# A change to a kernel

A Trainium2 kernel in raw Bass. Each change is traced through the code before it is run; then its result is given, and at the end why.

## The inputs

From the reference program:

~~~python
kernel_name = 'mk_prb_d1_jaxref_r8_58298f'
_drawn_inputs = setup_inputs
def setup_inputs(seed: int=0):
    np.random.seed(seed)
    _w = jnp.asarray
    def _L0_attn_setup():
        import jax, jax.numpy as jnp
        import numpy as np
        N_HEAD = 16
        key = jax.random.key(seed)
        k1, k2, k3, k4, k5 = jax.random.split(key, 5)
        B, T, C = (8, 256, 128)
        hs = C // N_HEAD
        return {'ids': jax.random.normal(k1, (B, T, C), dtype=jnp.float32), 'qkv_w': jax.random.normal(k2, (3 * hs, C), dtype=jnp.float32) * C ** (-0.5), 'qkv_b': jax.random.normal(k3, (3 * hs,), dtype=jnp.float32) * 0.02, 'proj_w': jax.random.normal(k4, (C, C), dtype=jnp.float32) * C ** (-0.5), 'proj_b': jax.random.normal(k5, (C,), dtype=jnp.float32) * 0.02}
    _L0_attn_in = _L0_attn_setup()
    def _L0_ffn_setup():
        import jax, jax.numpy as jnp
        import numpy as np
        B, T, D, FF, E, TOP_K = (4, 256, 128, 512, 8, 2)
        key = jax.random.key(seed)
        k0, k1, k2, k3 = jax.random.split(key, 4)
        x = jax.random.normal(k0, (B, T, D), dtype=jnp.float32)
        router_w = jax.random.normal(k1, (E, D), dtype=jnp.float32) * D ** (-0.5)
        w1 = jax.random.normal(k2, (E, D, FF), dtype=jnp.float32) * D ** (-0.5)
        w2 = jax.random.normal(k3, (E, FF, D), dtype=jnp.float32) * FF ** (-0.5)
        return {'x': x, 'router_w': router_w, 'w1': w1, 'w2': w2}
    _L0_ffn_in = _L0_ffn_setup()
    _d = {'L0_attn_ids': _L0_attn_in['ids'], 'L0_attn_qkv_w': _L0_attn_in['qkv_w'], 'L0_attn_qkv_b': _L0_attn_in['qkv_b'], 'L0_attn_proj_w': _L0_attn_in['proj_w'], 'L0_attn_proj_b': _L0_attn_in['proj_b'], 'L0_ffn_router_w': _L0_ffn_in['router_w'], 'L0_ffn_w1': _L0_ffn_in['w1'], 'L0_ffn_w2': _L0_ffn_in['w2']}
    _x0 = _d['L0_attn_ids']
    _d['L0_attn_ids'] = jax.random.normal(jax.random.fold_in(jax.random.key(seed), 1), (16, 256, 128), dtype=_x0.dtype)
    del _x0
    return _d
def setup_inputs(seed=0):
    import zlib
    import numpy as np
    out = dict(_drawn_inputs(seed))
    spreads = {}
    factors = {'L0_attn_proj_b': 198.065,
     'L0_ffn_router_w': 8.0,
     'L0_ffn_w1': 7.826,
     'L0_ffn_w2': 7.146,
     'L0_attn_qkv_b': 2.726}
    for name, (base, spread) in spreads.items():
        noise = np.random.default_rng([zlib.crc32(name.encode()), seed]).standard_normal(out[name].shape)
        drawn = base * np.exp(spread * noise) if base else spread * noise
        out[name] = jnp.asarray(drawn.astype(out[name].dtype))
    for name, factor in factors.items():
        out[name] = (out[name] * factor).astype(out[name].dtype)
    return out
~~~

## The kernel

This version passes the check below.

~~~python
from contextlib import ExitStack
import concourse.bass as bass
from concourse import mybir
ALU = mybir.AluOpType
ACT = mybir.ActivationFunctionType
AX = mybir.AxisListType
F32 = mybir.dt.float32
BF16 = mybir.dt.bfloat16
I32 = mybir.dt.int32
U32 = mybir.dt.uint32
P = 128
EPS = 1e-5
FILL = -3.0e38
class Steps:
    def __init__(self, engine, semaphore):
        self.engine, self.semaphore, self.count, self.base = engine, semaphore, 0, 0
    def end(self, instruction):
        instruction.then_inc(self.semaphore, 1)
        self.count += 1
    def settle(self):
        self.engine.wait_ge(self.semaphore, self.base + self.count)
def layer_program(nc, ids, qkv_w, qkv_b, proj_w, proj_b, router_w, w1, w2, out):
    B, T, D = ids.shape
    HS = qkv_w.shape[0] // 3
    NH = D // HS
    KROW, VROW, RROW = 32, 64, 72
    ROWS = RROW + router_w.shape[0]
    E, _, FF = w1.shape
    N = B * T
    NT = N // P
    TG = 4
    NG = NT // TG
    ITEMS = 2 * NT
    CT = ITEMS // E
    HALF = 512
    HT = HALF // P
    PLACES = 2 * N // P
    EARLY = 2 * CT
    RAMP = 16
    FC = FF // P
    BT = T // P
    PAIRS = B // 2
    assert D == P and T == 2 * P and NG == E and PAIRS == NG and B == 2 * E and CT * P == 2 * HALF and HS == 8 and E == 8
    x_rows = ids.rearrange("b t d -> (b t) d").rearrange("(i p) d -> p i d", p=P)
    out_rows = out.rearrange("b t d -> (b t) d").rearrange("(i p) d -> p i d", p=P)
    xn_dram = nc.dram_tensor("xn_scratch", [N, D], F32).ap()
    xn_rows = xn_dram.rearrange("(i p) d -> p i d", p=P)
    y_dram = nc.dram_tensor("y_scratch", [2 * N, D], F32).ap()
    y_rows = y_dram.rearrange("(k i p) d -> p k i d", k=2, p=P)
    w1_rows = w1.rearrange("e d f -> d e f")
    w2_rows = w2.rearrange("e (c p) d -> p e c d", p=P)
    with ExitStack() as ctx:
        def sb(name, shape, dt=F32):
            return ctx.enter_context(nc.sbuf_tensor(name, shape, dt))
        def sem(name):
            return ctx.enter_context(nc.semaphore(name))
        bank = [ctx.enter_context(nc.psum_tensor(f"bank{n}", [P, 512], F32)) for n in range(8)]
        turn_ps, mid_ps, y_ps, back_ps = bank[0:2], bank[2:4], bank[4:6], bank[6:8]
        x_all = sb("x_all", [P, NT, D])
        base = sb("base", [P, NT, D])
        qkv_t = sb("qkv_t", [P, N])
        logits = sb("logits", [P, NT, E])
        stats = sb("stats", [P, 2, TG, 6])
        mv = sb("mv", [P, 2, TG, 2])
        eps = sb("eps", [P, TG])
        var_eps = sb("var_eps", [P, 2, TG])
        power = sb("power", [P, TG])
        rstd = sb("rstd", [P, 2, TG])
        xn = sb("xn", [P, 2, TG, D])
        xn_t = sb("xn_t", [P, 2, TG * P])
        w_in = sb("w_in", [P, D])
        w_in_t = sb("w_in_t", [P, P])
        in_bias = sb("in_bias", [P, 1])
        proj_in = sb("proj_in", [P, D])
        proj_sum = sb("proj_sum", [P, HS])
        proj_t = sb("proj_t", [P, D])
        out_bias = sb("out_bias", [P, D])
        ident = sb("ident", [P, P])
        not_before = sb("not_before", [P, P], BF16)
        ones = sb("ones", [P, P], BF16)
        lane = sb("lane", [P, 1])
        item_tile = sb("item_tile", [P, ITEMS], BF16)
        prefer = sb("prefer", [P, E])
        best = sb("best", [P, 2, NT])
        hit = sb("hit", [P, 2, NT, E])
        hit_rank = sb("hit_rank", [P, NT])
        choice = sb("choice", [P, 2, NT, E])
        rest = sb("rest", [P, NT, E])
        chosen = sb("chosen", [P, E * NT], BF16)
        through = sb("through", [P, E * NT])
        place = sb("place", [P, E * NT])
        zeros = sb("zeros", [P, E * NT])
        pos = sb("pos", [P, ITEMS])
        pos_i = sb("pos_i", [P, ITEMS], I32)
        lo_i = sb("lo_i", [P, ITEMS], I32)
        hi_i = sb("hi_i", [P, ITEMS], I32)
        lo = sb("lo", [P, ITEMS], BF16)
        hi = sb("hi", [P, ITEMS], BF16)
        late = sb("late", [P, 2 * NT * D])
        y_in = late[:].rearrange("p (k i d) -> p k i d", k=2, i=NT)
        ramp = late[:, 0:P * ITEMS // 2].bitcast(BF16).rearrange("p (h j) -> p h j", j=ITEMS)
        lo_hot = late[:, P * ITEMS // 2:P * ITEMS].bitcast(BF16).rearrange("p (h j) -> p h j", j=ITEMS)
        hi_hot = sb("hi_hot", [P, PLACES, ITEMS], BF16)
        hi_val = sb("hi_val", [P, 2, PLACES, ITEMS], BF16)
        part = sb("part", [P, 2, PLACES])
        item = sb("item", [P, PLACES])
        second = sb("second", [P, PLACES])
        item_u = sb("item_u", [P, PLACES], U32)
        token_u = sb("token_u", [P, PLACES], U32)
        gap = sb("gap", [P, NT])
        weight = sb("weight", [P, 2, NT])
        wsum = sb("wsum", [P, NT])
        w1_s = [sb(f"w1_s{s}", [P, FF]) for s in range(2)]
        w2_s = [sb(f"w2_s{s}", [P, FC, D]) for s in range(2)]
        token_s = [sb(f"token_s{s}", [P, CT], U32) for s in range(2)]
        item_s = [sb(f"item_s{s}", [P, CT], U32) for s in range(2)]
        rows_s = [sb(f"rows_s{s}", [P, CT, D]) for s in range(2)]
        rows_t = sb("rows_t", [P, 2, HALF])
        mid = sb("mid", [P, FC, HALF])
        y_t = sb("y_t", [P, 2, HALF])
        y_s = [sb(f"y_s{s}", [P, CT, D]) for s in range(2)]
        k_s = [sb(f"k_s{s}", [P, 2 * T]) for s in range(2)]
        v_s = [sb(f"v_s{s}", [P, 2 * T]) for s in range(2)]
        vp_s = [sb(f"vp_s{s}", [P, 2 * BT, D]) for s in range(2)]
        wei_s = [[sb(f"wei_s{s}{a}", [P, 3 * P]) for a in range(2)] for s in range(2)]
        x_in = [sem(f"x_in{g}") for g in range(NG)]
        x_ready = sem("x_ready")
        w_in_zero = sem("w_in_zero")
        bias_zero = sem("bias_zero")
        w_in_in = sem("w_in_in")
        small_in = sem("small_in")
        proj_loaded = sem("proj_loaded")
        consts = sem("consts")
        pool_step = sem("pool_step")
        dve_step = sem("dve_step")
        held = sem("held")
        held_pe = sem("held_pe")
        mv_ready = sem("mv_ready")
        var_ready = sem("var_ready")
        rstd_ready = sem("rstd_ready")
        xn_ready = sem("xn_ready")
        xn_stored = [sem(f"xn_stored{s}") for s in range(2)]
        w_in_turned = sem("w_in_turned")
        w_in_ready = sem("w_in_ready")
        proj_summed = sem("proj_summed")
        proj_turned = sem("proj_turned")
        proj_ready = sem("proj_ready")
        xn_turned = sem("xn_turned")
        xn_t_ready = sem("xn_t_ready")
        logits_done = sem("logits_done")
        logits_ready = sem("logits_ready")
        qkv_done = sem("qkv_done")
        qkv_ready = sem("qkv_ready")
        kv_in = [sem(f"kv_in{s}") for s in range(2)]
        chosen_ready = sem("chosen_ready")
        counted = sem("counted")
        gap_ready = sem("gap_ready")
        gap_exp = sem("gap_exp")
        hot_ready = sem("hot_ready")
        listed = sem("listed")
        list_ready = sem("list_ready")
        w_loaded = [sem(f"w_loaded{s}") for s in range(2)]
        gathered = [[sem(f"gathered{s}{c}") for c in range(2)] for s in range(2)]
        scattered = [sem(f"scattered{s}") for s in range(2)]
        rows_turned = sem("rows_turned")
        rows_t_ready = sem("rows_t_ready")
        mid_done = sem("mid_done")
        mid_ready = sem("mid_ready")
        y_t_done = sem("y_t_done")
        y_t_ready = sem("y_t_ready")
        y_turned = sem("y_turned")
        y_ready = sem("y_ready")
        y_free = sem("y_free")
        ramp_start = sem("ramp_start")
        kv_zero = sem("kv_zero")
        proj_zero = sem("proj_zero")
        wei_done = sem("wei_done")
        wei_out = sem("wei_out")
        wei_ready = sem("wei_ready")
        vp_done = sem("vp_done")
        vp_ready = sem("vp_ready")
        att_done = sem("att_done")
        att_out = sem("att_out")
        x_added = sem("x_added")
        scaled = sem("scaled")
        weights_ready = sem("weights_ready")
        out_bias_in = sem("out_bias_in")
        combined = sem("combined")
        out_stored = sem("out_stored")
        block = ctx.enter_context(nc.Block())
        @block.sync
        def _(sp):
            for g in range(NG // 2):
                sp.dma_start(x_all[:, g * TG:(g + 1) * TG, :], x_rows[:, g * TG:(g + 1) * TG, :]).then_inc(x_in[g], 16)
            def keys_values(i, p):
                at = i * (2 * T)
                sp.dma_start(k_s[p][0:HS, :], qkv_t[KROW:KROW + HS, bass.ds(at, 2 * T)]).then_inc(kv_in[p], 16)
                sp.dma_start(v_s[p][0:HS, :], qkv_t[VROW:VROW + HS, bass.ds(at, 2 * T)]).then_inc(kv_in[p], 16)
            sp.wait_ge(kv_zero, 4)
            for s in range(2):
                sp.sem_inc(xn_stored[s], 16)
            AHEAD = 5
            for g in range(-AHEAD, NG):
                if g + AHEAD < NG:
                    sp.wait_ge(x_in[g + AHEAD], 16)
                    sp.sem_inc(x_ready, 1)
                if g >= 0:
                    sp.wait_ge(xn_ready, g + 1)
                    sp.dma_start(xn_rows[:, g * TG:(g + 1) * TG, :], xn[:, g % 2, :, :]).then_inc(xn_stored[g % 2], 16)
                if g in (3, 4):
                    sp.wait_ge(qkv_ready, g - 2)
                    keys_values(g - 3, g - 3)
            for s in range(2):
                sp.dma_start(w1_s[s][:], w1_rows[:, s, :]).then_inc(w_loaded[s], 16)
                sp.dma_start(w2_s[s][:], w2_rows[:, s, :, :]).then_inc(w_loaded[s], 16)
            sp.wait_ge(qkv_ready, NG)
            with sp.Fori(1, PAIRS // 2) as j:
                for p in range(2):
                    sp.wait_ge(vp_done, j * 2 + (p - 1))
                    keys_values(j * 2 + p, p)
            with sp.Fori(0, E // 2 - 1) as it:
                for s in range(2):
                    e = it * 2 + (2 + s)
                    sp.wait_ge(y_t_done, it * 4 + (2 + 2 * s))
                    sp.dma_start(w1_s[s][:], w1_rows[:, bass.ds(e, 1), :]).then_inc(w_loaded[s], 16)
                    sp.dma_start(w2_s[s][:], w2_rows[:, bass.ds(e, 1), :, :]).then_inc(w_loaded[s], 16)
            for s in range(2):
                sp.wait_ge(scattered[s], 16 * CT * E // 2)
            for g in range(NG):
                for k in range(2):
                    sp.dma_start(y_in[:, k, g * TG:(g + 1) * TG, :],
                                 y_rows[:, k, g * TG:(g + 1) * TG, :]).then_inc(x_in[g], 16)
            for g in range(NG):
                sp.wait_ge(combined, g + 1)
                sp.dma_start(out_rows[:, g * TG:(g + 1) * TG, :], base[:, g * TG:(g + 1) * TG, :]).then_inc(out_stored, 16)
            sp.wait_ge(out_stored, 16 * NG)
        @block.gpsimd
        def _(pool):
            step = Steps(pool, pool_step)
            nc.gpsimd.memset(w_in[:], 0.0).then_inc(w_in_zero, 1)
            nc.gpsimd.memset(in_bias[:], 0.0).then_inc(bias_zero, 1)
            nc.gpsimd.memset(power[:], -0.5)
            nc.gpsimd.memset(eps[:], EPS)
            step.end(nc.gpsimd.memset(ident[:], 0.0))
            step.settle()
            nc.gpsimd.affine_select(out=ident[:], in_=ident[:], compare_op=ALU.not_equal, fill=1.0, base=0,
                                    pattern=[[-1, P]], channel_multiplier=1).then_inc(consts, 1)
            nc.gpsimd.iota(ramp[:, 0:RAMP, :], [[1, RAMP], [0, ITEMS]], base=0, channel_multiplier=0,
                           allow_small_or_imprecise_dtypes=True).then_inc(ramp_start, 1)
            for s in range(2):
                nc.gpsimd.memset(k_s[s][:], 0.0).then_inc(kv_zero, 1)
                nc.gpsimd.memset(v_s[s][:], 0.0).then_inc(kv_zero, 1)
            nc.gpsimd.memset(proj_t[:], 0.0).then_inc(proj_zero, 1)
            with pool.Fori(0, NG // 2) as it:
                for s in range(2):
                    g = it * 2 + s
                    pool.wait_ge(mv_ready, g + 1)
                    nc.gpsimd.tensor_tensor(var_eps[:, s, :], mv[:, s, :, 1], eps[:], ALU.add).then_inc(var_ready, 1)
                    pool.wait_ge(var_ready, g + 1)
                    nc.gpsimd.tensor_tensor(rstd[:, s, :], var_eps[:, s, :], power[:], ALU.pow).then_inc(rstd_ready, 1)
            nc.gpsimd.memset(not_before[:], -1.0)
            nc.gpsimd.memset(ones[:], 1.0)
            nc.gpsimd.memset(zeros[:], 0.0)
            nc.gpsimd.iota(item_tile[:], [[1, ITEMS]], base=0, channel_multiplier=0, allow_small_or_imprecise_dtypes=True)
            nc.gpsimd.iota(lane[:], [[0, 1]], base=0, channel_multiplier=1, allow_small_or_imprecise_dtypes=True)
            step.end(nc.gpsimd.iota(prefer[:], [[-1, E]], base=E, channel_multiplier=0,
                                    allow_small_or_imprecise_dtypes=True))
            step.settle()
            nc.gpsimd.affine_select(out=not_before[:], in_=not_before[:], compare_op=ALU.is_ge, fill=0.0,
                                    base=0, pattern=[[-1, P]], channel_multiplier=1).then_inc(consts, 1)
            def mask(i, p):
                for a in range(2):
                    pool.wait_ge(wei_out, i * 2 + (a + 1))
                    pool.sem_inc(held, 1)
                    diagonal = wei_s[p][a][:].rearrange("p (b t) -> p b t", t=P)[:, 0:3:2, :]
                    nc.gpsimd.affine_select(out=diagonal, in_=diagonal, compare_op=ALU.is_ge, fill=0.0, base=0,
                                            pattern=[[0, 2], [1, P]], channel_multiplier=-1).then_inc(wei_ready, 1)
            with pool.Fori(0, PAIRS // 2 - 1) as j:
                for p in range(2):
                    mask(j * 2 + p, p)
            pool.sem_inc(y_free, 2)
            def take_tokens(e, s):
                step.end(nc.gpsimd.tensor_copy(token_s[s][:], token_u[:, bass.ds(e * CT, CT)]))
                step.settle()
                pool.sem_inc(held, 1)
            def gather(s, first=0, end=CT):
                for t in range(first, end):
                    nc.gpsimd.indirect_dma_start(
                        out=rows_s[s][:, t, :], out_offset=None, in_=xn_dram,
                        in_offset=bass.IndirectOffsetOnAxis(ap=token_s[s][:, t:t + 1], axis=0),
                    ).then_inc(gathered[s][t // HT], 16)
            def scatter(e, s):
                step.end(nc.gpsimd.tensor_copy(item_s[s][:], item_u[:, bass.ds(e * CT, CT)]))
                step.settle()
                for c in range(2):
                    pool.wait_ge(y_ready, e * 2 + (c + 3))
                    pool.sem_inc(held, 1)
                    for t in range(c * HT, (c + 1) * HT):
                        nc.gpsimd.indirect_dma_start(
                            out=y_dram, out_offset=bass.IndirectOffsetOnAxis(ap=item_s[s][:, t:t + 1], axis=0),
                            in_=y_s[s][:, t, :], in_offset=None,
                        ).then_inc(scattered[s], 16)
            pool.wait_ge(list_ready, 1)
            for s in range(2):
                pool.wait_ge(xn_stored[s], 16 * (NG // 2 + 1))
            take_tokens(0, 0)
            gather(0, 0, 3)
            mask(PAIRS - 2, 0)
            gather(0, 3, 7)
            mask(PAIRS - 1, 1)
            gather(0, 7, CT)
            take_tokens(1, 1)
            gather(1)
            pool.wait_ge(list_ready, 2)
            def exchange(e, s):
                pool.wait_ge(rows_turned, e * 2 + 2)
                take_tokens(e + 2, s)
                gather(s)
            def confirm(s, count):
                pool.wait_ge(scattered[s], count * (16 * CT))
                pool.sem_inc(y_free, 1)
            exchange(0, 0)
            scatter(0, 0)
            start = step.count
            with pool.Fori(0, (E - 4) // 2) as it:
                step.base = it * 4
                for s in (1, 0):
                    e = it * 2 + (2 - s)
                    exchange(e, s)
                    confirm(1 - s, it + 1)
                    scatter(e, s)
                assert step.count == start + 4
            step.base, step.count = 0, start + 4 * ((E - 4) // 2)
            exchange(E - 3, 1)
            confirm(0, E // 2 - 1)
            scatter(E - 3, 1)
            confirm(1, E // 2 - 1)
            scatter(E - 2, 0)
            scatter(E - 1, 1)
        @block.scalar
        def _(act):
            act.wait_ge(w_in_zero, 1)
            act.dma_start(w_in[0:HS, :], qkv_w[0:HS, :]).then_inc(w_in_in, 16)
            act.dma_start(w_in[KROW:KROW + HS, :], qkv_w[HS:2 * HS, :]).then_inc(w_in_in, 16)
            act.dma_start(w_in[VROW:VROW + HS, :], qkv_w[2 * HS:3 * HS, :]).then_inc(w_in_in, 16)
            act.dma_start(w_in[RROW:ROWS, :], router_w).then_inc(w_in_in, 16)
            for g in range(NG // 2, NG):
                act.dma_start(x_all[:, g * TG:(g + 1) * TG, :], x_rows[:, g * TG:(g + 1) * TG, :]).then_inc(x_in[g], 16)
            act.wait_ge(bias_zero, 1)
            act.dma_start(in_bias[0:HS, :], qkv_b[0:HS].unsqueeze(1)).then_inc(small_in, 16)
            act.dma_start(in_bias[KROW:KROW + HS, :], qkv_b[HS:2 * HS].unsqueeze(1)).then_inc(small_in, 16)
            act.dma_start(in_bias[VROW:VROW + HS, :], qkv_b[2 * HS:3 * HS].unsqueeze(1)).then_inc(small_in, 16)
            act.sem_inc(att_out, 2)
            def xn_t_out(g, s):
                act.wait_ge(xn_turned, g + 3)
                nc.scalar.copy(xn_t[:, s, :], turn_ps[s][:]).then_inc(xn_t_ready, 1)
            def features_out(g, s):
                act.wait_ge(logits_done, g + 1)
                nc.scalar.copy(logits[:, bass.ds(g * TG, TG), :],
                               y_ps[s][:, 0:TG * E].rearrange("p (t c) -> p t c", t=TG)).then_inc(logits_ready, 1)
                act.wait_ge(qkv_done, g + 1)
                nc.scalar.activation(qkv_t[:, bass.ds(g * (TG * P), TG * P)], mid_ps[s][:],
                                     ACT.Identity, bias=in_bias[:, 0:1]).then_inc(qkv_ready, 1)
            xn_t_out(0, 0)
            act.dma_start(proj_in[:], proj_w).then_inc(proj_loaded, 16)
            act.dma_start(out_bias[:], proj_b.unsqueeze(0).to_broadcast([P, D])).then_inc(out_bias_in, 16)
            act.wait_ge(small_in, 48)
            with act.Fori(0, NG // 2 - 1) as it:
                for s in range(2):
                    g = it * 2 + s
                    xn_t_out(g + 1, 1 - s)
                    features_out(g, s)
            xn_t_out(NG - 1, 1)
            features_out(NG - 2, 0)
            features_out(NG - 1, 1)
            act.wait_ge(proj_turned, 1)
            act.wait_ge(proj_zero, 1)
            nc.scalar.copy(proj_t[0:HS, :], back_ps[0][0:HS, 0:P]).then_inc(proj_ready, 1)
            def scores_out(i, p):
                for a in range(2):
                    act.wait_ge(wei_done, i * 2 + (a + 1))
                    nc.scalar.copy(wei_s[p][a][:], turn_ps[a][:, 0:3 * P]).then_inc(wei_out, 1)
            def values_out(i, p):
                act.wait_ge(vp_done, i + 1)
                nc.scalar.copy(vp_s[p][:].rearrange("p t d -> p (t d)"), mid_ps[p][:]).then_inc(vp_ready, 1)
            def attention_out(i, p):
                for a in range(2):
                    act.wait_ge(att_done, i * 2 + (a + 1))
                    nc.scalar.copy(base[:, bass.ds(i * (2 * BT) + a * BT, BT), :],
                                   y_ps[a][:, 0:BT * D].rearrange("p (t d) -> p t d", t=BT)).then_inc(att_out, 1)
            scores_out(0, 0)
            values_out(0, 0)
            with act.Fori(0, PAIRS // 2 - 1) as j:
                for p in range(2):
                    i = j * 2 + p
                    scores_out(i + 1, 1 - p)
                    values_out(i + 1, 1 - p)
                    attention_out(i, p)
            scores_out(PAIRS - 1, 1)
            values_out(PAIRS - 1, 1)
            attention_out(PAIRS - 2, 0)
            attention_out(PAIRS - 1, 1)
            act.wait_ge(gap_ready, 1)
            nc.scalar.activation(gap[:], gap[:], ACT.Exp).then_inc(gap_exp, 1)
            with act.Fori(0, E) as e:
                for c in range(2):
                    for f in range(FC):
                        act.wait_ge(mid_done, e * (2 * FC) + (c * FC + f + 1))
                        nc.scalar.activation(mid[:, f, :], mid_ps[f % 2][:], ACT.Gelu).then_inc(mid_ready, 1)
            act.wait_ge(weights_ready, 1)
            for g in range(NG):
                act.wait_ge(x_in[g], 48)
                for i in range(g * TG, (g + 1) * TG):
                    last = nc.scalar.activation(y_in[:, 0, i, :], y_in[:, 0, i, :], ACT.Copy, scale=weight[:, 0, i:i + 1])
                last.then_inc(scaled, 1)
        @block.vector
        def _(dve):
            step = Steps(dve, dve_step)
            def statistics(g, s):
                dve.wait_ge(x_ready, g + 1)
                for t in range(TG):
                    nc.vector.bn_stats(stats[:, s, t, :], x_all[:, bass.ds(g * TG + t, 1), :].squeeze(1))
                dve.drain()
                for t in range(TG):
                    last = nc.vector.bn_aggr(mv[:, s, t, :], stats[:, s, t, :])
                last.then_inc(mv_ready, 1)
            def normalise(g, s, it):
                dve.wait_ge(rstd_ready, g + 1)
                dve.wait_ge(xn_stored[s], it * 16 + 16)
                dve.wait_ge(xn_turned, g + 1)
                for t in range(TG):
                    last = nc.vector.tensor_scalar(xn[:, s, t, :], x_all[:, bass.ds(g * TG + t, 1), :].squeeze(1),
                                                   mv[:, s, t, 0:1], rstd[:, s, t:t + 1], ALU.subtract, ALU.mult)
                last.then_inc(xn_ready, 1)
            statistics(0, 0)
            dve.wait_ge(w_in_turned, 1)
            nc.vector.tensor_copy(w_in_t[:], mid_ps[0][:, 0:P]).then_inc(w_in_ready, 1)
            with dve.Fori(0, NG // 2 - 1) as it:
                for s in range(2):
                    g = it * 2 + s
                    statistics(g + 1, 1 - s)
                    normalise(g, s, it)
            dve.wait_ge(proj_loaded, 16)
            nc.vector.tensor_reduce(proj_sum[:], proj_in[:].rearrange("c (h d) -> c d h", h=NH), AX.X,
                                    ALU.add).then_inc(proj_summed, 1)
            statistics(NG - 1, 1)
            normalise(NG - 2, 0, NG // 2 - 1)
            normalise(NG - 1, 1, NG // 2 - 1)
            dve.wait_ge(ramp_start, 1)
            n = RAMP
            while n < P:
                step.end(nc.vector.tensor_scalar(ramp[:, n:2 * n, :], ramp[:, 0:n, :], float(n), None, ALU.add))
                step.settle()
                n *= 2
            dve.wait_ge(consts, 2)
            dve.wait_ge(logits_ready, NG)
            per_token = [P, NT, E]
            for k, left in enumerate((logits[:], rest[:])):
                step.end(nc.vector.tensor_reduce(best[:, k, :], left, AX.X, ALU.max))
                step.settle()
                step.end(nc.vector.tensor_tensor(hit[:, k, :, :], left,
                                                 best[:, k, :].unsqueeze(2).to_broadcast(per_token), ALU.is_equal))
                step.settle()
                step.end(nc.vector.tensor_tensor(hit[:, k, :, :], hit[:, k, :, :],
                                                 prefer[:].unsqueeze(1).to_broadcast(per_token), ALU.mult))
                step.settle()
                step.end(nc.vector.tensor_reduce(hit_rank[:], hit[:, k, :, :], AX.X, ALU.max))
                step.settle()
                step.end(nc.vector.tensor_tensor(choice[:, k, :, :], hit[:, k, :, :],
                                                 hit_rank[:].unsqueeze(2).to_broadcast(per_token), ALU.is_equal))
                step.settle()
                if k == 0:
                    step.end(nc.vector.scalar_tensor_tensor(rest[:], choice[:, 0, :, :], FILL, logits[:], ALU.mult,
                                                            ALU.add))
                    step.settle()
            nc.vector.tensor_tensor(chosen[:].rearrange("p (e i) -> p i e", e=E), choice[:, 0, :, :],
                                    choice[:, 1, :, :], ALU.add).then_inc(chosen_ready, 1)
            nc.vector.tensor_tensor(gap[:], best[:, 1, :], best[:, 0, :], ALU.subtract).then_inc(gap_ready, 1)
            dve.wait_ge(counted, 1)
            step.end(nc.vector.tensor_tensor_scan(through[:], back_ps[1][:, 0:NT * E], zeros[:], 0.0, ALU.add, ALU.add))
            step.settle()
            step.end(nc.vector.tensor_tensor(place[:], through[:], back_ps[0][:, 0:NT * E], ALU.add))
            step.settle()
            by_expert = place[:].rearrange("p (e i) -> p i e", e=E)
            for k in range(2):
                step.end(nc.vector.tensor_tensor(hit[:, k, :, :], choice[:, k, :, :], by_expert, ALU.mult))
            step.settle()
            step.end(nc.vector.tensor_reduce(pos[:], hit[:].rearrange("p k i e -> p (k i) e"), AX.X, ALU.add))
            step.settle()
            step.end(nc.vector.tensor_copy(pos_i[:], pos[:]))
            step.settle()
            nc.vector.tensor_scalar(lo_i[:], pos_i[:], P - 1, None, ALU.bitwise_and)
            step.end(nc.vector.tensor_scalar(hi_i[:], pos_i[:], 7, None, ALU.logical_shift_right))
            step.settle()
            nc.vector.tensor_copy(lo[:], lo_i[:])
            step.end(nc.vector.tensor_copy(hi[:], hi_i[:]))
            step.settle()
            def high_parts(a, b):
                n = b - a
                hot = hi_hot[:, a:b, :]
                step.end(nc.vector.tensor_tensor(hot, ramp[:, a:b, :], hi[:].unsqueeze(1).to_broadcast([P, n, ITEMS]),
                                                 ALU.is_equal))
                step.settle()
                nc.vector.tensor_scalar(hi_val[:, 0, a:b, :], hot, lane[:, 0:1], None, ALU.mult)
                return nc.vector.tensor_tensor(hi_val[:, 1, a:b, :], hot,
                                               item_tile[:].unsqueeze(1).to_broadcast([P, n, ITEMS]), ALU.mult)
            def list_out(a, b, ps):
                n = b - a
                step.end(nc.vector.tensor_copy(part[:, :, a:b], ps[:, 0:2 * n].rearrange("p (v h) -> p v h", v=2)))
                step.settle()
                step.end(nc.vector.scalar_tensor_tensor(item[:, a:b], part[:, 1, a:b], float(P), part[:, 0, a:b],
                                                        ALU.mult, ALU.add))
                step.settle()
                nc.vector.tensor_copy(item_u[:, a:b], item[:, a:b])
                step.end(nc.vector.tensor_scalar(second[:, a:b], item[:, a:b], float(N), -float(N), ALU.is_ge, ALU.mult))
                step.settle()
                nc.vector.tensor_tensor(token_u[:, a:b], item[:, a:b], second[:, a:b], ALU.add).then_inc(list_ready, 1)
            high_parts(0, EARLY)
            for k in range(2):
                items = slice(k * NT, (k + 1) * NT)
                nc.vector.tensor_tensor(lo_hot[:, :, items], ramp[:, :, items],
                                        lo[:, items].unsqueeze(1).to_broadcast([P, P, NT]), ALU.is_equal).then_inc(hot_ready, 1)
            dve.wait_ge(listed, 1)
            list_out(0, EARLY, back_ps[0])
            high_parts(EARLY, PLACES).then_inc(hot_ready, 1)
            dve.wait_ge(listed, 2)
            list_out(EARLY, PLACES, back_ps[1])
            dve.sem_inc(y_ready, 2)
            def rows_out(e, c):
                dve.wait_ge(rows_turned, e * 2 + (c + 1))
                nc.vector.tensor_copy(rows_t[:, c, :], turn_ps[c][:]).then_inc(rows_t_ready, 1)
            def expert(e, s, more):
                part_of_base = base[:, bass.ds(e * TG, TG), :]
                nc.vector.tensor_tensor(part_of_base, part_of_base, x_all[:, bass.ds(e * TG, TG), :],
                                        ALU.add).then_inc(x_added, 1)
                for c in range(2):
                    dve.wait_ge(y_t_done, e * 2 + (c + 1))
                    nc.vector.tensor_copy(y_t[:, c, :], y_ps[c][:]).then_inc(y_t_ready, 1)
                    if c == 1 and more:
                        rows_out(e + 1, 0)
                        rows_out(e + 1, 1)
                    if c == 1:
                        dve.wait_ge(x_added, e + 1)
                        nc.vector.tensor_tensor(part_of_base, part_of_base,
                                                out_bias[:].unsqueeze(1).to_broadcast([P, TG, D]), ALU.add)
                    dve.wait_ge(y_turned, e * 2 + (c + 1))
                    dve.wait_ge(y_free, e + 1)
                    nc.vector.tensor_copy(y_s[s][:, c * HT:(c + 1) * HT, :].rearrange("p t d -> p (t d)"),
                                          back_ps[c][:]).then_inc(y_ready, 1)
            rows_out(0, 0)
            rows_out(0, 1)
            dve.wait_ge(att_out, B + 2)
            dve.wait_ge(out_bias_in, 16)
            with dve.Fori(0, E // 2 - 1) as it:
                for s in range(2):
                    expert(it * 2 + s, s, True)
            expert(E - 2, 0, True)
            expert(E - 1, 1, False)
            dve.wait_ge(gap_exp, 1)
            step.end(nc.vector.tensor_scalar(wsum[:], gap[:], 1.0, None, ALU.add))
            step.settle()
            step.end(nc.vector.reciprocal(weight[:, 0, :], wsum[:]))
            step.settle()
            nc.vector.tensor_tensor(weight[:, 1, :], gap[:], weight[:, 0, :], ALU.mult).then_inc(weights_ready, 1)
            dve.wait_ge(weights_ready, 1)
            for g in range(NG):
                part_of_base = base[:, g * TG:(g + 1) * TG, :]
                dve.wait_ge(x_in[g], 48)
                for i in range(g * TG, (g + 1) * TG):
                    last = nc.vector.scalar_tensor_tensor(base[:, i, :], y_in[:, 1, i, :], weight[:, 1, i:i + 1],
                                                          base[:, i, :], ALU.mult, ALU.add)
                step.end(last)
                step.settle()
                dve.wait_ge(scaled, g + 1)
                nc.vector.tensor_tensor(part_of_base, part_of_base, y_in[:, 0, g * TG:(g + 1) * TG, :],
                                        ALU.add).then_inc(combined, 1)
        @block.tensor
        def _(pe):
            pe.wait_ge(consts, 1)
            def keep_busy(count):
                with pe.Fori(0, count):
                    pe.matmul(back_ps[1][:, 0:P], ident[:], ident[:], start=True, stop=True)
            keep_busy(10)
            pe.wait_ge(w_in_in, 64)
            pe.transpose(mid_ps[0][:, 0:P], w_in[:], ident[:]).then_inc(w_in_turned, 1)
            pe.sem_inc(xn_turned, 2)
            def turn_group(g, s):
                pe.wait_ge(xn_ready, g + 1)
                for t in range(TG):
                    last = pe.transpose(turn_ps[s][:, t * P:(t + 1) * P], xn[:, s, t, :], ident[:])
                last.then_inc(xn_turned, 1)
            def features(g, s):
                pe.wait_ge(xn_t_ready, g + 1)
                for t in range(TG):
                    last = pe.matmul(y_ps[s][:, t * E:(t + 1) * E], xn_t[:, s, t * P:(t + 1) * P],
                                     w_in_t[:, RROW:ROWS], start=True, stop=True)
                last.then_inc(logits_done, 1)
                pe.matmul(mid_ps[s][:], w_in_t[:], xn_t[:, s, :],
                          start=True, stop=True).then_inc(qkv_done, 1)
            keep_busy(8)
            turn_group(0, 0)
            pe.wait_ge(w_in_ready, 1)
            with pe.Fori(0, NG // 2 - 1) as it:
                for s in range(2):
                    g = it * 2 + s
                    turn_group(g + 1, 1 - s)
                    features(g, s)
            turn_group(NG - 1, 1)
            features(NG - 2, 0)
            pe.wait_ge(proj_summed, 1)
            pe.transpose(back_ps[0][0:HS, 0:P], proj_sum[:], ident[:]).then_inc(proj_turned, 1)
            features(NG - 1, 1)
            def scores(i, p, j):
                pe.wait_ge(kv_in[p], j * 32 + 32)
                for a in range(2):
                    at = i * (2 * T) + a * T
                    keys = k_s[p][:, a * T:(a + 1) * T]
                    pe.matmul(turn_ps[a][:, 0:T], keys[:, 0:P], qkv_t[:, bass.ds(at, T)], start=True, stop=True)
                    pe.matmul(turn_ps[a][:, T:T + P], keys[:, P:T], qkv_t[:, bass.ds(at + P, P)],
                              start=True, stop=True).then_inc(wei_done, 1)
            def project_values(i, p):
                for t in range(2 * BT):
                    last = pe.matmul(mid_ps[p][:, t * D:(t + 1) * D], v_s[p][:, t * P:(t + 1) * P], proj_t[:],
                                     start=True, stop=True)
                last.then_inc(vp_done, 1)
            def weigh_values(i, p):
                pe.wait_ge(vp_ready, i + 1)
                for a in range(2):
                    pe.wait_ge(wei_ready, i * 2 + (a + 1))
                    pe.wait_ge(att_out, i * 2 + (a + 1))
                    wei, values = wei_s[p][a], vp_s[p]
                    pe.matmul(y_ps[a][:, 0:D], wei[:, 0:P], values[:, a * BT, :], start=True, stop=True)
                    pe.matmul(y_ps[a][:, D:2 * D], wei[:, P:T], values[:, a * BT, :], start=True, stop=False)
                    pe.matmul(y_ps[a][:, D:2 * D], wei[:, T:T + P], values[:, a * BT + 1, :],
                              start=False, stop=True).then_inc(att_done, 1)
            def attention(i, p, j):
                pe.wait_ge(wei_out, i * 2 + 2)
                scores(i + 1, 1 - p, j + p)
                project_values(i + 1, 1 - p)
                weigh_values(i, p)
            def more_attention(first, end):
                with pe.Fori(first, end) as j:
                    for p in range(2):
                        attention(j * 2 + p, p, j)
            def list_items(a, b, ps):
                for t in range(ITEMS):
                    if a == 0 and t % NT == 0:
                        pe.wait_ge(hot_ready, t // NT + 1)
                    last = pe.matmul(ps[:, 0:2 * (b - a)], lo_hot[:, :, t], hi_val[:, :, a:b, t],
                                     start=t == 0, stop=t == ITEMS - 1)
                last.then_inc(listed, 1)
            pe.wait_ge(qkv_ready, NG)
            scores(0, 0, 0)
            pe.wait_ge(proj_ready, 1)
            project_values(0, 0)
            attention(0, 0, 0)
            pe.wait_ge(chosen_ready, 1)
            pe.matmul(back_ps[0][:, 0:NT * E], not_before[:], chosen[:], start=True, stop=True)
            pe.matmul(back_ps[1][:, 0:NT * E], ones[:], chosen[:], start=True, stop=True).then_inc(counted, 1)
            attention(1, 1, 0)
            more_attention(1, 2)
            list_items(0, EARLY, back_ps[0])
            more_attention(2, PAIRS // 2 - 1)
            pe.wait_ge(wei_out, 2 * (PAIRS - 1))
            scores(PAIRS - 1, 1, PAIRS // 2 - 1)
            project_values(PAIRS - 1, 1)
            pe.wait_ge(hot_ready, 3)
            list_items(EARLY, PLACES, back_ps[1])
            weigh_values(PAIRS - 2, 0)
            weigh_values(PAIRS - 1, 1)
            def turn_rows(e, s, c, it):
                pe.wait_ge(gathered[s][c], it * (16 * HT) + 16 * HT)
                for t in range(HT):
                    last = pe.transpose(turn_ps[c][:, t * P:(t + 1) * P], rows_s[s][:, c * HT + t, :], ident[:])
                last.then_inc(rows_turned, 1)
            def up(e, s, c):
                pe.wait_ge(rows_t_ready, e * 2 + (c + 1))
                for f in range(FC):
                    if f >= 2:
                        pe.wait_ge(mid_ready, e * (2 * FC) + (FC * c + f - 1))
                    pe.matmul(mid_ps[f % 2][:], w1_s[s][:, f * P:(f + 1) * P], rows_t[:, c, :],
                              start=True, stop=True).then_inc(mid_done, 1)
            def down(e, s, c):
                for f in range(FC):
                    pe.wait_ge(mid_ready, e * (2 * FC) + (FC * c + f + 1))
                    last = pe.matmul(y_ps[c][:], w2_s[s][:, f, :], mid[:, f, :], start=f == 0, stop=f == FC - 1)
                last.then_inc(y_t_done, 1)
            def turn_back(e, s, c):
                pe.wait_ge(y_t_ready, e * 2 + (c + 1))
                pe.wait_ge(y_ready, e * 2 + (c + 1))
                for t in range(HT):
                    last = pe.transpose(back_ps[c][:, t * P:(t + 1) * P], y_t[:, c, t * P:(t + 1) * P], ident[:])
                last.then_inc(y_turned, 1)
            def expert(e, s, it, more):
                pe.wait_ge(w_loaded[s], it * 32 + 32)
                up(e, s, 0)
                down(e, s, 0)
                up(e, s, 1)
                turn_back(e, s, 0)
                down(e, s, 1)
                if more:
                    for c in range(2):
                        turn_rows(e + 1, 1 - s, c, it + s)
                turn_back(e, s, 1)
            for c in range(2):
                turn_rows(0, 0, c, 0)
            pe.wait_ge(att_out, B + 2)
            with pe.Fori(0, E // 2 - 1) as it:
                for s in range(2):
                    expert(it * 2 + s, s, it, True)
            expert(E - 2, 0, E // 2 - 1, True)
            expert(E - 1, 1, E // 2 - 1, False)
_INS = ["L0_attn_ids", "L0_attn_qkv_w", "L0_attn_qkv_b", "L0_attn_proj_w", "L0_attn_proj_b",
        "L0_ffn_router_w", "L0_ffn_w1", "L0_ffn_w2"]
def kernel(**inputs):
    import numpy as np
    import concourse.bacc as bacc
    from concourse.bass_utils import run_bass_kernel_spmd
    nc = bacc.Bacc("TRN2", target_bir_lowering=False, num_devices=1)
    arrays, args = {}, []
    for name in _INS:
        a = np.ascontiguousarray(inputs[name])
        arrays[f"in_{name}"] = a
        args.append(nc.dram_tensor(f"in_{name}", a.shape, mybir.dt.from_np(a.dtype), kind="ExternalInput").ap())
    shape = inputs["L0_attn_ids"].shape
    result = nc.dram_tensor("out_rows", shape, F32, kind="ExternalOutput").ap()
    layer_program(nc, *args, result)
    run = run_bass_kernel_spmd(nc, [arrays], core_ids=[0])
    return run.results[0]["out_rows"]
~~~

## The check

Each version is built for the chip and then run in the instruction-level simulator with its race detector on. The run must end, and the outputs must be finite and agree with the reference within bounds. A version can fail by a data race, a semaphore race, a deadlock, NaN or inf, wrong values, a read of memory that it has not written, or a refusal by the build. The simulator fills memory that was never written with NaN and refuses most reads of bytes that still belong to an earlier tile. The race detector takes semaphore waits and drains, with what follows from them, as order. Queue order serves between TensorE's matmuls and transposes, except in the row-tile case below; on another engine it does not order a compute instruction's write after an earlier compute instruction's read, whatever the distance. It also counts as data races, when nothing orders them, two engines on one PSUM bank and 32-partition quadrant, reads included; two matmuls from different row tiles of one tiling mode into one bank and quadrant; and two Pool instructions in which different Q7 cores both read or both write the same 16 partitions, the cores being counted from each operand's start partition. A wait on an engine's compute instruction covers its earlier compute instructions. Most reads of SBUF or PSUM bytes last written under another tensor's name are refused, padding included.

## Change 1, to the kernel above

~~~diff
--- before.py
+++ after.py
@@ -40,6 +40,7 @@
     FC = FF // P
     BT = T // P
     PAIRS = B // 2
+    VECTOR_TILES = 3
     assert D == P and T == 2 * P and NG == E and PAIRS == NG and B == 2 * E and CT * P == 2 * HALF and HS == 8 and E == 8
     x_rows = ids.rearrange("b t d -> (b t) d").rearrange("(i p) d -> p i d", p=P)
     out_rows = out.rearrange("b t d -> (b t) d").rearrange("(i p) d -> p i d", p=P)
@@ -64,6 +65,7 @@
         mv = sb("mv", [P, 2, TG, 2])
         eps = sb("eps", [P, TG])
         var_eps = sb("var_eps", [P, 2, TG])
+        shift = sb("shift", [P, 2])
         power = sb("power", [P, TG])
         rstd = sb("rstd", [P, 2, TG])
         xn = sb("xn", [P, 2, TG, D])
@@ -139,6 +141,8 @@
         var_ready = sem("var_ready")
         rstd_ready = sem("rstd_ready")
         xn_ready = sem("xn_ready")
+        shift_ready = sem("shift_ready")
+        xn_last_ready = sem("xn_last_ready")
         xn_stored = [sem(f"xn_stored{s}") for s in range(2)]
         w_in_turned = sem("w_in_turned")
         w_in_ready = sem("w_in_ready")
@@ -196,7 +200,6 @@
                 at = i * (2 * T)
                 sp.dma_start(k_s[p][0:HS, :], qkv_t[KROW:KROW + HS, bass.ds(at, 2 * T)]).then_inc(kv_in[p], 16)
                 sp.dma_start(v_s[p][0:HS, :], qkv_t[VROW:VROW + HS, bass.ds(at, 2 * T)]).then_inc(kv_in[p], 16)
-            sp.wait_ge(kv_zero, 4)
             for s in range(2):
                 sp.sem_inc(xn_stored[s], 16)
             AHEAD = 5
@@ -206,7 +209,10 @@
                     sp.sem_inc(x_ready, 1)
                 if g >= 0:
                     sp.wait_ge(xn_ready, g + 1)
+                    sp.wait_ge(xn_last_ready, g + 1)
                     sp.dma_start(xn_rows[:, g * TG:(g + 1) * TG, :], xn[:, g % 2, :, :]).then_inc(xn_stored[g % 2], 16)
+                if g == 3:
+                    sp.wait_ge(kv_zero, 4)
                 if g in (3, 4):
                     sp.wait_ge(qkv_ready, g - 2)
                     keys_values(g - 3, g - 3)
@@ -258,6 +264,11 @@
                     nc.gpsimd.tensor_tensor(var_eps[:, s, :], mv[:, s, :, 1], eps[:], ALU.add).then_inc(var_ready, 1)
                     pool.wait_ge(var_ready, g + 1)
                     nc.gpsimd.tensor_tensor(rstd[:, s, :], var_eps[:, s, :], power[:], ALU.pow).then_inc(rstd_ready, 1)
+                    pool.wait_ge(rstd_ready, g + 1)
+                    pool.sem_inc(held, 1)
+                    nc.gpsimd.tensor_scalar(shift[:, s:s + 1], mv[:, s, TG - 1, 0:1], rstd[:, s, TG - 1:TG], -1.0,
+                                            ALU.mult, ALU.mult).then_inc(shift_ready, 1)
+                    pool.wait_ge(xn_last_ready, g + 1)
             nc.gpsimd.memset(not_before[:], -1.0)
             nc.gpsimd.memset(ones[:], 1.0)
             nc.gpsimd.memset(zeros[:], 0.0)
@@ -304,11 +315,11 @@
             for s in range(2):
                 pool.wait_ge(xn_stored[s], 16 * (NG // 2 + 1))
             take_tokens(0, 0)
-            gather(0, 0, 3)
+            gather(0, 0, 2)
             mask(PAIRS - 2, 0)
-            gather(0, 3, 7)
+            gather(0, 2, 5)
             mask(PAIRS - 1, 1)
-            gather(0, 7, CT)
+            gather(0, 5, CT)
             take_tokens(1, 1)
             gather(1)
             pool.wait_ge(list_ready, 2)
@@ -351,6 +362,13 @@
             act.dma_start(in_bias[KROW:KROW + HS, :], qkv_b[HS:2 * HS].unsqueeze(1)).then_inc(small_in, 16)
             act.dma_start(in_bias[VROW:VROW + HS, :], qkv_b[2 * HS:3 * HS].unsqueeze(1)).then_inc(small_in, 16)
             act.sem_inc(att_out, 2)
+            def normalise_last(g, s, it):
+                act.wait_ge(shift_ready, g + 1)
+                act.wait_ge(xn_stored[s], it * 16 + 16)
+                act.wait_ge(xn_turned, g + 1)
+                nc.scalar.activation(xn[:, s, TG - 1, :], x_all[:, bass.ds(g * TG + TG - 1, 1), :].squeeze(1),
+                                     ACT.Identity, bias=shift[:, s:s + 1],
+                                     scale=rstd[:, s, TG - 1:TG]).then_inc(xn_last_ready, 1)
             def xn_t_out(g, s):
                 act.wait_ge(xn_turned, g + 3)
                 nc.scalar.copy(xn_t[:, s, :], turn_ps[s][:]).then_inc(xn_t_ready, 1)
@@ -361,7 +379,9 @@
                 act.wait_ge(qkv_done, g + 1)
                 nc.scalar.activation(qkv_t[:, bass.ds(g * (TG * P), TG * P)], mid_ps[s][:],
                                      ACT.Identity, bias=in_bias[:, 0:1]).then_inc(qkv_ready, 1)
+            normalise_last(0, 0, 0)
             xn_t_out(0, 0)
+            normalise_last(1, 1, 0)
             act.dma_start(proj_in[:], proj_w).then_inc(proj_loaded, 16)
             act.dma_start(out_bias[:], proj_b.unsqueeze(0).to_broadcast([P, D])).then_inc(out_bias_in, 16)
             act.wait_ge(small_in, 48)
@@ -369,6 +389,7 @@
                 for s in range(2):
                     g = it * 2 + s
                     xn_t_out(g + 1, 1 - s)
+                    normalise_last(g + 2, s, it + 1)
                     features_out(g, s)
             xn_t_out(NG - 1, 1)
             features_out(NG - 2, 0)
@@ -428,10 +449,11 @@
                 dve.wait_ge(rstd_ready, g + 1)
                 dve.wait_ge(xn_stored[s], it * 16 + 16)
                 dve.wait_ge(xn_turned, g + 1)
-                for t in range(TG):
+                for t in range(VECTOR_TILES):
                     last = nc.vector.tensor_scalar(xn[:, s, t, :], x_all[:, bass.ds(g * TG + t, 1), :].squeeze(1),
                                                    mv[:, s, t, 0:1], rstd[:, s, t:t + 1], ALU.subtract, ALU.mult)
                 last.then_inc(xn_ready, 1)
+                dve.wait_ge(shift_ready, g + 1)
             statistics(0, 0)
             dve.wait_ge(w_in_turned, 1)
             nc.vector.tensor_copy(w_in_t[:], mid_ps[0][:, 0:P]).then_inc(w_in_ready, 1)
@@ -586,6 +608,7 @@
             pe.sem_inc(xn_turned, 2)
             def turn_group(g, s):
                 pe.wait_ge(xn_ready, g + 1)
+                pe.wait_ge(xn_last_ready, g + 1)
                 for t in range(TG):
                     last = pe.transpose(turn_ps[s][:, t * P:(t + 1) * P], xn[:, s, t, :], ident[:])
                 last.then_inc(xn_turned, 1)
@@ -597,7 +620,7 @@
                 last.then_inc(logits_done, 1)
                 pe.matmul(mid_ps[s][:], w_in_t[:], xn_t[:, s, :],
                           start=True, stop=True).then_inc(qkv_done, 1)
-            keep_busy(8)
+            keep_busy(11)
             turn_group(0, 0)
             pe.wait_ge(w_in_ready, 1)
             with pe.Fori(0, NG // 2 - 1) as it:
@@ -661,12 +684,9 @@
             more_attention(1, 2)
             list_items(0, EARLY, back_ps[0])
             more_attention(2, PAIRS // 2 - 1)
-            pe.wait_ge(wei_out, 2 * (PAIRS - 1))
-            scores(PAIRS - 1, 1, PAIRS // 2 - 1)
-            project_values(PAIRS - 1, 1)
+            attention(PAIRS - 2, 0, PAIRS // 2 - 1)
             pe.wait_ge(hot_ready, 3)
             list_items(EARLY, PLACES, back_ps[1])
-            weigh_values(PAIRS - 2, 0)
             weigh_values(PAIRS - 1, 1)
             def turn_rows(e, s, c, it):
                 pe.wait_ge(gathered[s][c], it * (16 * HT) + 16 * HT)
~~~

### Trace

1. Hunks in order.
 - `VECTOR_TILES = 3`, `shift` [P,2], and semaphores `shift_ready` and `xn_last_ready` are added.
 - SP: `sp.wait_ge(kv_zero, 4)` moves from the start to g == 3, and the store of `xn` also waits on `xn_last_ready`.
 - Pool: the rstd loop gains a wait on `rstd_ready`, a `tensor_scalar` into `shift`, and a wait on `xn_last_ready`.
 - Pool: the first gather is split 0-2, 2-5, 5-8 instead of 0-3, 3-7, 7-8.
 - ACT: `normalise_last` writes `xn[:, s, 3, :]` and is called for groups 0, 1 and g+2.
 - DVE: `normalise` does three tiles and ends with a wait on `shift_ready`.
 - PE: `turn_group` also waits on `xn_last_ready`; `keep_busy` goes 8 to 11; the tail uses `attention(6, 0, 3)`, so `weigh_values(6)` precedes the second `list_items`.
 Constants: NT=32, NG=8, CT=8, PAIRS=8, E=8, EARLY=16, PLACES=64.

2. Are all groups and tiles of `xn` written? DVE writes t=0,1,2. ACT writes t=3 for groups 0 and 1 before its loop, then for g+2 with g=0..5, that is 2..7. Slot of g+2 is s and its trip is it+1, as passed. Eight increments of `xn_last_ready` result, matching SP, PE and Pool waits up to 8.

3. Is the ACT write of `xn[:, s, 3]` ordered after earlier readers? For g=4, s=0, it=2: `xn_stored[0] >= 48` is 16 preset plus the stores of groups 0 and 2. `xn_turned >= 5` is 2 preset plus groups 0, 1, 2. Both readers of group 2 are done. For g=7: `xn_stored[1] >= 64` is the preset plus groups 1, 3, 5; `xn_turned >= 8` covers group 5. Group 0 needs only the presets, set by SP and PE.
 Could group g's own store meet the wait early? That store needs `xn_last_ready >= g+1`, so it cannot be issued before this ACT instruction.

4. Are ACT's inputs written? `x_all` group g: `x_in[g]`, then SP's `x_ready`, then DVE's `mv_ready`, Pool's `rstd_ready`, then `shift_ready`, which ACT waits on. `shift` and `rstd` are written by Pool no later than that increment. On Pool, the `shift` instruction waits on `rstd_ready >= g+1`, so its pointer scalar has landed.

5. Write-after-read on the small buffers, slot s, group g to g+2.
 - `shift` and `rstd`: Pool passes `xn_last_ready >= g+1` before the next trip, and ACT's read is inside that instruction. Pool's own read of `rstd` precedes `shift_ready`, which ACT awaited.
 - `rstd` read by DVE in `normalise(g)`: Pool's rewrite waits `mv_ready >= g+3`, set by `statistics(g+2)`, issued after `normalise(g)` on DVE; a wait on a compute instruction covers earlier compute instructions.
 - `mv` read by Pool for `shift`: `statistics(g+2)` follows `dve.wait_ge(shift_ready, g+1)` at the end of `normalise(g)`. For g=5, the rewrite is `statistics(7, 1)` after the loop, and `normalise(5)` has waited for 6.
 - `mv` read by DVE itself: `dve.drain()` lies between that read and the next `bn_aggr`.

6. Does the new ring of waits deadlock? First trips: `statistics(0)` gives `mv_ready` 1; Pool gives `shift_ready` 1 and stops at `xn_last_ready >= 1`. ACT's `normalise_last(0)` comes before any wait on a turned group, so it runs once PE presets `xn_turned`. PE needs `w_in_in` 64, issued earlier by ACT. DVE's `statistics(1)` needs only `x_ready` 2 and `w_in_turned`; Pool reaches `shift_ready` 2, and ACT, after `xn_t_out(0)`, runs group 1.
 Middle trip g=2 on ACT: `xn_t_out(3)` needs `turn_group(3)`, hence `xn_last_ready` 4, done in ACT trip 1. `normalise_last(4)` needs `shift_ready` 5; Pool trip 4 needs `xn_last_ready` 4 (done) and `statistics(4)`, which follows `normalise(2)`. It also needs the store of group 2, whose `xn_last_ready` 3 is done. `features_out(2)` needs `features(2)`, after `turn_group(3)`; satisfied.
 Last: g=5 does group 7, then `xn_t_out(7)`. No wait points forward.

7. SP's later wait on `kv_zero`: the first `keys_values` is at g=3, below the moved wait, and p=1 at g=4 is later on SP. The four memsets precede Pool's loop. At g=3 SP has passed `xn_last_ready` 4, then needs `qkv_ready` 1: `features_out(0)` on ACT precedes `normalise_last(3)`. At g=4, `features_out(1)` precedes `normalise_last(4)` likewise. No cycle.

8. Operand legality. Pool's `tensor_scalar` takes SBUF [P,1] fp32 input, an SBUF [P,1] pointer scalar and an immediate; no PSUM. All start at partition 0, so each Q7 core stays in its own partitions. ACT's Identity uses per-partition bias and scale, which the Trainium skill's ScalarE page describes as a fused `scale * in + bias`. The result is x·rstd − mean·rstd, the same normalisation within fp32 rounding. A near-tied routing choice could flip, but the rounding is as small as that of the existing arithmetic. Growth in SBUF is tiny.

9. Gather split: tiles 0-7 each appear once, and `gathered[0][t // HT]` still receives 4×16 on each half. Is the mask delayed into a cycle? `mask(6, 0)` waits `wei_out` 14, which scores(6) in `attention(5)` supplies. It first needs `list_ready` 1, from the first `list_items`, issued on PE after `more_attention(1, 2)` and so before PE's new stopping point.

10. PE tail: `attention(6, 0, 3)` waits `wei_out >= 14`, runs scores(7) with `kv_in[1] >= 128`, projects values 7, then weighs 6. These are the values of the removed lines. `weigh_values(6)` needs `vp_ready` 7, `wei_ready` 14 and `att_out` 14 (2 preset plus i up to 5). `wei_ready` 14 comes from Pool's mask, which needs no `list_ready` 2; Pool awaits that only after `gather(1)`. `take_tokens(1, 1)` reads `token_u[8:16]`, inside EARLY. So moving the second `list_items` behind it closes no cycle.
 Banks: weighing uses `y_ps`, the list uses `back_ps[1]`, whose DVE scan precedes `hot_ready` 3. `turn_rows(0)` overwrites `turn_ps` only after `weigh_values(7)` awaited `wei_ready` 16, which implies ACT's copies of both banks.

11. `keep_busy(11)` writes only `back_ps[1]`, long before DVE reads it, with the counting matmul between on PE.

12. Weighing: no fault was found. The riskiest new access is Pool's read of `mv` for `shift` against DVE's next `bn_aggr` in that slot, closed by `dve.wait_ge(shift_ready, g + 1)`; its companion, ACT's read of `rstd`, is closed by `pool.wait_ge(xn_last_ready, g + 1)`. What remains is a small chance of a routing flip or a builder limit not visible here. The forecast is a pass.

Verdict before the run: it passes the check (chance of passing: 90 in 100).

### Result

The version passed the check.

## Why change 1 passed

A near version failed with a data race:

~~~text
RaceCondition: Single-core race (core 0)
WRITE(mv) without proper synchronization with prior op READ(mv) which is Pool instruction #20, but this WRITE is only synchronized with Pool instructions through #19.
Prior Instruction I-256 :  PL TensorScalarPtr wait:S[rstd_ready]>=R[Pool_tmp_249] out=[dt.float32@shift_set:[[2, 128], [1, 1]]] in=[dt.float32@mv_set+6:[[16, 128], [1, 1]], dt.float32@rstd_set+3:[[8, 128], [1, 1]], -1] op0=AluOpType.mult reverse0=False op1=AluOpType.mult reverse1=False apply_transpose=False is_tensor_scalar_addr=False is_scalar_tensor_tensor=False is_tensor_tensor_scan=False negate_second_output=False  update:S[shift_ready]++1
[cut]
~~~

From that version to this one:

~~~diff
--- before.py
+++ after.py
@@ -266,6 +266,8 @@
                     nc.gpsimd.tensor_tensor(rstd[:, s, :], var_eps[:, s, :], power[:], ALU.pow).then_inc(rstd_ready, 1)
                     pool.wait_ge(rstd_ready, g + 1)
+                    pool.sem_inc(held, 1)
                     nc.gpsimd.tensor_scalar(shift[:, s:s + 1], mv[:, s, TG - 1, 0:1], rstd[:, s, TG - 1:TG], -1.0,
                                             ALU.mult, ALU.mult).then_inc(shift_ready, 1)
+                    pool.wait_ge(xn_last_ready, g + 1)
             nc.gpsimd.memset(not_before[:], -1.0)
             nc.gpsimd.memset(ones[:], 1.0)
@@ -452,4 +454,5 @@
                                                    mv[:, s, t, 0:1], rstd[:, s, t:t + 1], ALU.subtract, ALU.mult)
                 last.then_inc(xn_ready, 1)
+                dve.wait_ge(shift_ready, g + 1)
             statistics(0, 0)
             dve.wait_ge(w_in_turned, 1)
~~~

The place most easily broken is the mean in `mv`, which gained a late reader. Pool's new `nc.gpsimd.tensor_scalar(shift[:, s:s + 1], mv[:, s, TG - 1, 0:1], ...)` reads it after the `rstd_ready` increment, while `statistics(g + 2)` rewrites the same slot on DVE. Before that rewrite, `normalise(g)` waits for `rstd_ready`, `xn_stored` and `xn_turned`. The first covers Pool only through the `ALU.pow` instruction, and the others concern groups no later than g-2.

The near version lacked `dve.wait_ge(shift_ready, g + 1)` at the end of `normalise`. Its message names the prior read: Pool instruction #20, the instruction that increments `shift_ready`, reading `mv_set+6`, which is slot 0, tile 3, the mean. DVE was ordered only through #19, likely the `pow`. The write is likely the tile-3 `bn_aggr` of `statistics(2, 0)`; the message does not print it.

With the line, DVE cannot reach `statistics(g + 2)` until the read of group g has completed. The last rewrite, `statistics(NG - 1, 1)`, follows `normalise(5)`, which waits for `shift_ready` 6.

The deciding rule comes from the message and the stated check: a wait on an engine's compute instruction covers that instruction and its earlier compute instructions, not a later one. The Trainium skill's architecture overview says engines run in parallel and synchronise only through semaphores, so the missing wait would be a real hazard on a chip (not run).

The trace in hindsight. Step 5 decided it: it found that `statistics(g+2)` "follows `dve.wait_ge(shift_ready, g + 1)` at the end of `normalise(g)`", the line that the near version lacked, and step 12 named this as the riskiest access. The recount agrees: 48 and 64 for `xn_stored`, 5 and 8 for `xn_turned`, 14 for `wei_out`, 128 for `kv_in[1]`, and 14 for `att_out` as 2 preset plus 12. The pass settles, for the simulator and the inputs checked, the doubts of step 12 about a routing flip and a builder limit. It does not settle the routing flip on a chip (not run).

To carry over. When a change adds a later read of a double-buffered value on another engine, check that the rewriter waits, directly or through another engine's wait, on a semaphore incremented by that read or a later compute instruction of the reader engine, since a wait on the reader engine's earlier increment does not cover it.
